# A change to a kernel

A Trainium2 kernel in Tile for eight cores. Each change is traced through the code before it is run; then its result is given, and at the end why.

## The inputs

From the reference program:

~~~python
kernel_name = 'mk_conv_preact_d2_conv_nhwc64_f3f681'
_drawn_inputs = setup_float32
def setup_float32(seed: int = 0):
    np.random.seed(seed)
    _w = jnp.asarray
    def _rec_inputs():
        import jax
        import jax.numpy as jnp
        _gk = jax.random.key(0)
        x = -0.000125 + 0.9999 * jax.random.normal(jax.random.fold_in(_gk, 1), (8, 256, 256, 64), jnp.float32)
        return x
    x = _rec_inputs()
    def _L0_conv_setup():
        import jax, jax.numpy as jnp
        import numpy as np
        N, R, C_IN, C_OUT, MODES = (8, 256, 64, 64, 16)
        key = jax.random.key(0)
        k1, k2, k3, k4, k5 = jax.random.split(key, 5)
        std = 1.0 / (C_IN * C_OUT) * np.sqrt(2.0)
        return {'X': jax.random.normal(k1, (N, R, R, C_IN), dtype=jnp.float32), 'W_res': jax.random.normal(k2, (C_IN, C_OUT), dtype=jnp.float32) / np.sqrt(C_IN), 'b_res': jax.random.normal(k3, (C_OUT,), dtype=jnp.float32) * 0.01, 'fw0': jax.random.normal(k4, (C_IN, C_OUT, MODES, MODES, 2), dtype=jnp.float32) * std, 'fw1': jax.random.normal(k5, (C_IN, C_OUT, MODES, MODES, 2), dtype=jnp.float32) * std}
    _L0_conv_all = _L0_conv_setup()
    _L0_conv_in = {k: v for k, v in _L0_conv_all.items() if k in ('W_res', 'b_res', 'fw0', 'fw1', )}
    del _L0_conv_all
    def _L1_conv_setup():
        import jax, jax.numpy as jnp
        import numpy as np
        M0F, M0B, M1 = (16, 16, 17)
        key = jax.random.key(0)
        k1, k2, k3 = jax.random.split(key, 3)
        X = jax.random.normal(k1, (16, 128, 128, 64), dtype=jnp.float32)
        kernel_re = jax.random.uniform(k2, (32, 17, 64, 64), dtype=jnp.float32)
        kernel_im = jax.random.uniform(k3, (32, 17, 64, 64), dtype=jnp.float32)
        return {'X': X, 'kernel_re': kernel_re, 'kernel_im': kernel_im}
    _L1_conv_all = _L1_conv_setup()
    _L1_conv_in = {k: v for k, v in _L1_conv_all.items() if k in ('kernel_re', 'kernel_im', )}
    del _L1_conv_all
    return {
        "x": x,
        "L0_conv_W_res": _L0_conv_in["W_res"],
        "L0_conv_b_res": _L0_conv_in["b_res"],
        "L0_conv_fw0": _L0_conv_in["fw0"],
        "L0_conv_fw1": _L0_conv_in["fw1"],
        "L1_conv_kernel_re": _L1_conv_in["kernel_re"],
        "L1_conv_kernel_im": _L1_conv_in["kernel_im"],
    }
def setup_float32(seed=0):
    import zlib
    import numpy as np
    out = dict(_drawn_inputs(seed))
    spreads = {}
    factors = {'L0_conv_b_res': 8.0, 'L0_conv_fw0': 64.0, 'L0_conv_fw1': 64.0}
    for name, (base, spread) in spreads.items():
        noise = np.random.default_rng([zlib.crc32(name.encode()), seed]).standard_normal(out[name].shape)
        drawn = base * np.exp(spread * noise) if base else spread * noise
        out[name] = jnp.asarray(drawn.astype(out[name].dtype))
    for name, factor in factors.items():
        out[name] = (out[name] * factor).astype(out[name].dtype)
    return out
def setup_inputs():
    return {k: jnp.asarray(v).astype(jnp.bfloat16) for k, v in setup_float32(0).items()}
~~~

## The kernel

This version passes the check below.

~~~python
import numpy as np
import ml_dtypes
from concourse import mybir, bass
from concourse.libnrt import PhysicalAddress, get_dma_mask_from_physical, logical_to_physical_core_id
G8 = [list(range(8))]
BF = mybir.dt.bfloat16
F32 = mybir.dt.float32
I32 = mybir.dt.int32
NLAND = 4
ALU = mybir.AluOpType
ACT = mybir.ActivationFunctionType
TH = 2.0 * np.pi / 256.0
NK = 17
POS = [ky // 2 if ky % 2 == 0 else 9 + ky // 2 for ky in range(NK)]
N_TOT = 65536.0
def input_shard_spec():
    e = ("core_a", "core_b", "hbm")
    return {
        "x": ("core_a", ("core_b", "hbm"), None, None),
        "L0_conv_fw0": (None, None, e, None, None),
        "L0_conv_fw1": (None, None, e, None, None),
        "L1_conv_kernel_re": (e, None, None, None),
        "L1_conv_kernel_im": (e, None, None, None),
    }
def _consts():
    p = np.arange(128)
    wp = np.arange(128)
    ky = np.arange(NK)
    g = np.zeros((128, 2, 3, NK))
    for wh in range(2):
        ph = TH * np.outer(wh * 128 + wp, ky)
        g[:, wh, 0] = np.sin(ph)
        g[:, wh, 1] = np.cos(ph)
        g[:, wh, 2] = -np.sin(ph)
    g2 = np.zeros((128, 128))
    for k in range(NK):
        al = (1.0 if k == 0 else 2.0) / N_TOT
        g2[2 * POS[k]] = al * np.cos(TH * k * wp)
        g2[2 * POS[k] + 1] = -al * np.sin(TH * k * wp)
    eye = np.eye(64)
    z = np.zeros((64, 64))
    mI = np.eye(128)
    mT = np.block([[z, -eye], [eye, z]])
    mD = np.block([[eye, z], [z, -eye]])
    mS = np.block([[z, eye], [eye, z]])
    sh = np.concatenate([g.reshape(128, -1), g2, mI, mT.T, mD.T, mS.T], axis=1)
    cores = []
    fcores = []
    for r in range(8):
        q, grp = r % 4, r // 4
        h = p // 2
        wh = p % 2
        H = 64 * q + h
        f1 = np.zeros((128, 2, NK, 2))
        for k in range(NK):
            for w_ in range(2):
                m = (wh == w_)
                f1[m, w_, k, 0] = np.cos(TH * k * H[m])
                f1[m, w_, k, 1] = np.sin(TH * k * H[m])
        inv = []
        for layer in range(2):
            I1 = np.zeros((128, 128))
            for par in range(2):
                sg = np.where((wh == 1) & (par == 1), -1.0, 1.0)
                for d in range(8):
                    for s in range(4):
                        if layer == 0:
                            kx = [2 * d, 2 * d + 1, 2 * d - 16, 2 * d - 15][s]
                        else:
                            e = 4 * d + s
                            kx = e if e < 16 else e - 32
                        row = par * 64 + (d * 4 + s) * 2
                        I1[row] = sg * np.cos(TH * kx * H)
                        I1[row + 1] = -sg * np.sin(TH * kx * H)
            inv.append(I1)
        a1 = (mI.T, mT.T) if r < 4 else (mD.T, mS.T)
        cores.append(np.concatenate([f1.reshape(128, -1), inv[0], inv[1], a1[0], a1[1]], axis=1))
        f = np.zeros((128, 8))
        f[:, grp] = 1.0
        if r == 0:
            f[:64, 2:4] = -N_TOT
            f[64:, 4:6] = -N_TOT
            f[:, 6] = N_TOT
        fcores.append(f)
    pm = ((p[:, None] % 64) // 2 == (p[None, :] % 64) // 2) / 131072.0
    sgn = np.where(p % 2 == 1, -1.0, 1.0).reshape(128, 1)
    fsh = np.concatenate([pm, np.eye(128), sgn], axis=1)
    bf = ml_dtypes.bfloat16
    return (sh.astype(bf), np.concatenate(cores, 0).astype(bf),
            fsh.astype(np.float32), np.concatenate(fcores, 0).astype(np.float32))
def kernel(tc, ins, outs):
    nc = tc.nc
    x, out = ins["x"], outs[0]
    c_sh, c_co, c_fs, c_fc = _consts()
    d_sh = nc.inline_tensor(c_sh, name="c_sh")
    d_co = nc.inline_tensor(c_co, name="c_co")
    d_fs = nc.inline_tensor(c_fs, name="c_fs")
    d_fc = nc.inline_tensor(c_fc, name="c_fc")
    from contextlib import ExitStack
    with ExitStack() as es:
        sb = es.enter_context(tc.sbuf_pool(name="sb", bufs=1))
        xp = es.enter_context(tc.sbuf_pool(name="xp", bufs=3))
        X = [None] * 4
        sh = sb.tile([128, c_sh.shape[1]], BF, name="sh")
        co = sb.tile([128, c_co.shape[1]], BF, name="co")
        fs = sb.tile([128, c_fs.shape[1]], F32, name="fs")
        fc = sb.tile([128, c_fc.shape[1]], F32, name="fc")
        Gm = sh[:, 0:102].rearrange("p (a f) -> p a f", a=2)
        G2 = sh[0:34, 102:230]
        cI, cT, cD, cS = [sh[:, 230 + 128 * i:230 + 128 * (i + 1)] for i in range(4)]
        F1 = co[:, 0:68]
        I1 = [co[:, 68 + 128 * i:68 + 128 * (i + 1)] for i in range(2)]
        L1m = [co[:, 324 + 128 * i:324 + 128 * (i + 1)] for i in range(2)]
        Pm = fs[:, 0:128]
        idf = fs[:, 128:256]
        sgn = fs[0:34, 256:257]
        gmask = fc[:, 0:2]
        dcm = fc[:, 2:6].rearrange("p (t s) -> p t s", t=2)
        ident = cI
        nc.scalar.dma_start(out=sh[:], in_=d_sh[:, :])
        X[0] = xp.tile([128, 128, 64], BF, name="X", tag="X")
        x0src = x[0].rearrange("h (a w) c -> (h a) w c", a=2)
        for i in range(4):
            nc.sync.dma_start(out=X[0][:, 32 * i:32 * i + 32, :], in_=x0src[:, 32 * i:32 * i + 32, :])
        pid_a = nc.scalar.partition_id()
        pid = nc.sync.partition_id()
        nc.scalar.dma_start(out=co[:], in_=d_co[bass.ds(pid_a * 128, 128), :])
        nc.scalar.dma_start(out=fs[:], in_=d_fs[:, :])
        nc.scalar.dma_start(out=fc[:], in_=d_fc[bass.ds(pid_a * 128, 128), :])
        Wp0 = sb.tile([128, 2, NK, 2, 64], BF, name="Wp0")
        KT = sb.tile([128, 2, NK, 2, 64], BF, name="KT")
        Wb = sb.tile([65, 128], BF, name="Wb")
        Wd = sb.tile([128, 2, 64], BF, name="Wd")
        dcr = sb.tile([65, 8], BF, name="dcr")
        Zr = sb.tile([34, 2, 8, 4, 2, 64], BF, name="Zr")
        wk = es.enter_context(tc.sbuf_pool(name="wk", bufs=1))
        wk2 = es.enter_context(tc.sbuf_pool(name="wk2", bufs=2))
        sm = es.enter_context(tc.psum_pool(name="sm", bufs=6))
        gpp = es.enter_context(tc.psum_pool(name="gpp", bufs=1))
        dmp = gpp.tile([128, 512], F32, name="dmp", tag="dmp")
        es.enter_context(tc.manual_schedule())
        NOSYNC = mybir.DependencyInfo(mybir.DependencyClass.Sync, mybir.DependencyReason.DATA)
        gate = {}
        def xload(u, dep=None, parts=range(4)):
            src = x[u].rearrange("h (a w) c -> (h a) w c", a=2)
            for i in parts:
                d = nc.sync.dma_start(out=X[u][:, 32 * i:32 * i + 32, :], in_=src[:, 32 * i:32 * i + 32, :])
                if dep is not None:
                    tc.add_manual_dep(d.ins, dep.ins.name, NOSYNC, reason="gate")
        def evac(i, o, a):
            if i % 2:
                nc.vector.tensor_copy(o, a)
            else:
                nc.scalar.copy(o, a)
        def fl(ap):
            return ap.rearrange("p a b -> p (a b)")
        wsb_es = ExitStack()
        wsb = wsb_es.enter_context(tc.sbuf_pool(name="wsb", bufs=1))
        wt = {}
        def wload():
            nc.sync.dma_start(out=Wb[0:64, 0:64], in_=ins["L0_conv_W_res"][:, :])
            nc.sync.dma_start(out=Wb[64:65, 0:64], in_=ins["L0_conv_b_res"].rearrange("(a c) -> a c", a=1))
            nc.sync.dma_start(out=Wd[0:64, 0, :], in_=ins["L0_conv_W_res"][:, :])
            nc.sync.dma_start(out=Wd[64:128, 1, :], in_=ins["L0_conv_W_res"][:, :])
            for a in range(2):
                Nt = wsb.tile([128, 4100], BF, name="Nt%d" % a)
                wt[a] = Nt
                src = ins["L0_conv_fw%d" % a].rearrange("i o j k r -> i (o j k r)")
                nc.sync.dma_start(out=Nt[0:64, 1:4097], in_=src)
                nc.sync.dma_start(out=Nt[64:128, 0:4096], in_=src)
            Kn = wsb.tile([128, 2 * NK, 2, 64], BF, name="Kn")
            wt["K"] = Kn
            for ri, nm in enumerate(("re", "im")):
                kv = ins["L1_conv_kernel_" + nm].rearrange("(a b) y i j -> b i a y j", a=2)
                for b in range(2):
                    for a in range(2):
                        nc.sync.dma_start(out=Kn[64 * b:64 * b + 64, a * NK:(a + 1) * NK, ri, :], in_=kv[b, :, a])
        def wrepack():
            nc.vector.memset(Wp0[:, :, 16], 0.0)
            nc.vector.memset(dcr[:], 0.0)
            nc.vector.tensor_copy(dcr[64:65, 0:2], fc[64:65, 6:7].to_broadcast([1, 2]))
            for a in range(2):
                v = wt[a][:, 1:4097].rearrange("p (o j k r) -> p o j k r", o=64, j=2, k=16)[:, :, :, :, 0]
                for j in range(2):
                    (nc.vector.tensor_copy if a else nc.scalar.copy)(Wp0[:, a, 0:16, j, :].rearrange("p k o -> p o k"), v[:, :, j, :])
        def wprep():
            yield ("wait", 20.0)
            KTv = KT[:].rearrange("p a k b i -> p (a k) (b i)")
            for n0 in range(0, 34, 8):
                nn = min(8, 34 - n0)
                pt = sm.tile([128, 8, 128], BF, name="pt", tag="sm")
                for n in range(nn):
                    nc.tensor.transpose(pt[:, n, :], wt["K"][:, n0 + n, :, :].rearrange("p r j -> p (r j)"), ident)
                evac(n0 // 8, KTv[:, n0:n0 + nn, :], pt[:, 0:nn, :])
                yield ("pe", 0.6)
            wsb_es.close()
            gate["land"] = es.enter_context(tc.sbuf_pool(name="lp", bufs=NLAND))
        def gram(u, gp, t):
            for j in range(8):
                i = 8 * t + j
                ch = fl(X[u][:, 2 * i:2 * i + 2, :])
                nc.tensor.matmul(gp[:], ch, ch, start=(i == 0), stop=(i == 63))
        def xtr(u, xT, t):
            pt = sm.tile([128, 8, 128], BF, name="xtp", tag="sm")
            for j in range(8):
                i = 8 * t + j
                nc.tensor.transpose(pt[:, j, :], fl(X[u][:, 2 * i:2 * i + 2, :]), ident)
            evac(t, xT[:, 8 * t:8 * t + 8, :], pt[:])
        def fwd(u, layer, gp):
            Xu = X[u]
            yield ("acq", "A")
            A = wk.tile([128, 68, 64], BF, name="A", tag="A")
            st = wk2.tile([128, 2], F32, name="st", tag="st")
            for i, c0 in enumerate(range(0, 64, 7)):
                n = min(7, 64 - c0)
                ps = sm.tile([128, 7, 68], F32, name="fps", tag="sm")
                for o_ in range(n):
                    nc.tensor.matmul(ps[:, o_, :], Xu[:, :, c0 + o_], F1, start=True, stop=True)
                evac(i, A[:, :, c0:c0 + n], ps[:, 0:n, :].rearrange("p c j -> p j c"))
                if c0 == 0:
                    gj = wk.tile([128, 128], F32, name="gj", tag="gj")
                    nc.vector.scalar_tensor_tensor(gj[:], gp[:], 1.0, idf, ALU.mult, ALU.mult, accum_out=st[:, 1:2])
                yield ("pe", 0.068 * n)
            yield ("rel", "G")
            yield ("wait", 0.7)
            S1 = wk2.tile([128, 8, 104], F32, name="S1", tag="S1")
            S1v = S1[:, :, 0:102].bitcast(BF).rearrange("p d (j f) -> p d j f", j=4)
            for t in range(2):
                pp = sm.tile([128, 9, 51], F32, name="pp", tag="sm")
                for k in range(9):
                    for wh in range(2):
                        j = wh * 34 + 2 * (8 * t + k)
                        nc.tensor.matmul(pp[:, k, :], fl(A[:, j:j + 2, :]), Gm[:, wh, :], start=(wh == 0), stop=(wh == 1))
                cp = nc.scalar.copy if t else nc.vector.tensor_copy
                if t == 0:
                    nc.vector.tensor_copy(st[:, 0:1], pp[:, 0, 17:18])
                    nc.vector.tensor_copy(S1[:, :, 102:104], st[:].unsqueeze(1).to_broadcast([128, 8, 2]))
                if layer == 0:
                    d0, e0 = (4 * t, 4 - 4 * t)
                    cp(S1v[:, d0:d0 + 4, 0:2, :].rearrange("p d j f -> p d (j f)"), pp[:, 0:8, :].rearrange("p (d j) f -> p d (j f)", j=2))
                    cp(S1v[:, e0:e0 + 4, 2:4, :], pp[:, 8:0:-1, :].rearrange("p (d j) f -> p d j f", j=2))
                else:
                    d0, e0 = (2 * t, 6 - 2 * t)
                    cp(S1v[:, d0:d0 + 2, :, :].rearrange("p d j f -> p d (j f)"), pp[:, 0:8, :].rearrange("p (d j) f -> p d (j f)", j=4))
                    cp(S1v[:, e0:e0 + 2, :, :], pp[:, 8:0:-1, :].rearrange("p (d j) f -> p d j f", j=4))
                yield ("pe", 0.6)
            yield ("rel", "A")
            yield ("acq", "R")
            R = wk2.tile([128, 8, 104], F32, name="R", tag="R")
            with tc.collective(replica_groups=G8, shared_outs=[R[:]], sems=1) as cc:
                (recv,) = cc.sems
                inc = cc.remote_dma_broadcast_einops(R[:], S1[:], remote_sem=recv, rearrange="R p S f -> S p R f")
                w = cc.wait_inc(recv, inc, acquire=[R[:]])
            gate[("R", u, layer)] = (R, w)
        def rsqrt(y, v):
            bits = wk.tile([128, 2], I32, name="bits", tag="bits")
            t = wk.tile([128, 2], F32, name="nt", tag="nt")
            hv = wk.tile([128, 2], F32, name="hv", tag="hv")
            nc.vector.tensor_scalar(bits[:], v[:].bitcast(I32), 1, None, ALU.logical_shift_right)
            nc.vector.tensor_scalar(y[:].bitcast(I32), bits[:], -1, 0x5F3759DF, ALU.mult, ALU.add)
            nc.vector.tensor_scalar(hv[:], v[:], -0.5, None, ALU.mult)
            for _ in range(2):
                nc.vector.tensor_tensor(t[:], y[:], y[:], ALU.mult)
                nc.vector.tensor_tensor(t[:], t[:], hv[:], ALU.mult)
                nc.vector.scalar_tensor_tensor(y[:], t[:], 1.5, y[:], ALU.add, ALU.mult)
        def mix(u, layer):
            R, _ = gate[("R", u, layer)]
            Rf = R[:, :, 102:104].rearrange("p (s r) f -> p s r f", s=2)
            stp = sm.tile([128, 2, 2], F32, name="stp", tag="sm")
            for r in range(4):
                nc.tensor.matmul(stp[:], Pm, Rf[:, :, r, :], start=(r == 0), stop=(r == 3))
            ms = wk.tile([128, 2, 2], F32, name="ms", tag="ms")
            v = wk.tile([128, 2], F32, name="v", tag="v")
            r_ = wk.tile([128, 2], F32, name="r_", tag="r_")
            ng = wk.tile([128, 2, 2], F32, name="ng", tag="ng")
            nc.vector.tensor_copy(ms[:], stp[:])
            nc.vector.tensor_tensor(v[:], ms[:, :, 0], ms[:, :, 0], ALU.mult)
            nc.vector.tensor_tensor(v[:], ms[:, :, 1], v[:], ALU.subtract)
            nc.vector.tensor_scalar(v[:], v[:], 0.0, 1e-5, ALU.max, ALU.add)
            rsqrt(r_, v)
            nc.vector.tensor_tensor(ng[:], dcm, ms[:, :, 0].unsqueeze(1).to_broadcast([128, 2, 2]), ALU.mult)
            up = sm.tile([128, 2, 4, 34], F32, name="up", tag="sm")
            Rv = R[:, :, 0:102].bitcast(BF).rearrange("p (s r) (j f) -> p s r j f", s=2, j=4)
            if layer == 0:
                grp = [(slice(0, 2), cI, cT), (slice(2, 4), cD, cS)]
            else:
                grp = [(slice(0, 4), L1m[0], L1m[1])]
            for sl, m1, m2 in grp:
                n = 0
                for m, f0 in ((m1, 17), (m2, 0)):
                    for r in range(4):
                        nc.tensor.matmul(up[:, :, sl, :], m, Rv[:, :, r, sl, f0:f0 + 34], start=(n == 0), stop=(n == 7))
                        n += 1
            yield ("pe", 1.2)
            yield ("rel", "R")
            Ub = wk2.tile([128, 2, NK, 2, 2, 2], BF, name="Ub", tag="Ub")
            for s in range(2):
                for a in range(2):
                    o = Ub[:, a, :, :, :, s].rearrange("p k b t -> p b t k")
                    i_ = up[:, s, 2 * a:2 * a + 2, :].rearrange("p b (t k) -> p b t k", t=2)
                    if a:
                        nc.vector.tensor_scalar(o, i_, r_[:, s:s + 1], None, ALU.mult)
                    else:
                        nc.scalar.activation(o, i_, ACT.Copy, scale=r_[:, s:s + 1])
            dcv = wk.tile([128, 2, 2], F32, name="dcv", tag="dcv")
            udc = up[:, :, 0, :].rearrange("p s (t k) -> p t s k", t=2)[:, :, :, 0]
            rb = r_[:].unsqueeze(1).to_broadcast([128, 2, 2])
            nc.vector.tensor_tensor(dcv[:], udc, ng[:], ALU.add)
            nc.vector.tensor_tensor(Ub[:, 0, 0, 0, :, :], dcv[:], rb, ALU.mult)
            W2 = None
            if layer == 0:
                nc.vector.tensor_tensor(dcr[0:64, 0:4].rearrange("p (t s) -> p t s", t=2), ng[0:64], r_[0:64].unsqueeze(1).to_broadcast([64, 2, 2]), ALU.mult)
                ro = wk.tile([128, 2], F32, name="ro", tag="ro")
                ro1 = wk.tile([128, 1], F32, name="ro1", tag="ro1")
                nc.vector.scalar_tensor_tensor(ro[:], r_[:], 1.0, gmask, ALU.mult, ALU.mult, accum_out=ro1[:])
                W2 = wk2.tile([128, 2, 64], BF, name="W2", tag="W2")
                nc.vector.tensor_scalar(W2[:], Wd[:], ro1[:], None, ALU.mult)
                gate[("W2", u)] = W2
            yield ("wait", 1.5)
            zp = sm.tile([128, 2, NK, 2, 2, 2], F32, name="zp", tag="sm")
            for a in range(2):
                for ky in range(NK):
                    wl = (KT if layer else Wp0)[:, a, ky, :, :].rearrange("p b o -> p (b o)")
                    dc = layer == 0 and a == 0 and ky == 0
                    rhs = Ub[:, a, ky, :, :, :].rearrange("p b t s -> p (b t s)")
                    zo = zp[:, a, POS[ky], :, :, :].rearrange("p b t s -> p (b t s)")
                    nc.tensor.matmul(zo, wl, rhs, start=True, stop=not dc)
                    if dc:
                        nc.tensor.matmul(zo, Wb[:], dcr[:], start=False, stop=True)
            yield ("pe", 1.2)
            Z = wk2.tile([128, 2, 2, 2, NK, 2], BF, name="Zs", tag="Zs")
            for b in range(2):
                pr = slice(64 * b, 64 * b + 64)
                zi = zp[pr, :, :, b, :, :].rearrange("p a k t s -> p s (a k) t")
                zo = Z[pr].rearrange("p s v a k t -> p s v (a k) t")
                for s in range(2):
                    evac(b, zo[:, s, 0, :, :], zi[:, s, :, :])
                evac(b, zo[:, :, 1, :, 0], zi[:, :, :, 1])
                evac(b, zo[:, :, 1, :, 1], zi[:, :, :, 0])
            yield ("wait", 1.0)
            zt = sm.tile([34, 2, 2, 2, 128], BF, name="zt", tag="sm")
            for s in range(2):
                for a in range(2):
                    for v_ in range(2):
                        nc.tensor.transpose(zt[:, v_, s, a, :], Z[:, s, v_, a, :, :].rearrange("p k t -> p (k t)"), ident)
            yield ("pe", 0.5)
            S2 = wk.tile([34, 2, 4, 4, 2, 64], BF, name="S2", tag="S2")
            zti = zt[:].rearrange("p v s a (b c) -> p v (s a b) c", b=2)
            nc.scalar.copy(S2[:, :, 0, :, 0, :], zti[:, 0])
            nc.vector.tensor_scalar(S2[:, :, 0, :, 1, :], zti[:, 1], sgn, None, ALU.mult)
            S2v = S2[:].rearrange("p s q j r c -> p s q (j r c)")
            for q_ in range(1, 4):
                for s_ in range(2):
                    (nc.scalar.copy if (q_, s_) in ((1, 0), (3, 1)) else nc.vector.tensor_copy)(S2v[:, s_, q_, :], S2v[:, s_, 0, :])
            S2v = S2v.rearrange("p s q f -> p (s q) f")
            yield ("acq", "Z")
            with tc.collective(replica_groups=G8, shared_outs=[Zr[:]], sems=1) as cc:
                (recv,) = cc.sems
                inc = 0
                for par, (p0, p1) in enumerate(((0, 18), (18, 34))):
                    inc += cc.remote_dma_broadcast_einops(
                        Zr[p0:p1, par].rearrange("p r j i c -> p r (j i c)"), S2v[p0:p1],
                        remote_sem=recv, rearrange="R p S f -> S p R f")
                gate[("Z", u, layer)] = cc.wait_inc(recv, inc, acquire=[Zr[:]])
            yield ("wait", 5.5)
        def inverse(u):
            yield ("acq", "B")
            B = wk.tile([128, 64, 128], BF, name="B", tag="B")
            lw = Zr[:].rearrange("p a r j i c -> p (a r j i) c")
            for t in range(16):
                ps = sm.tile([128, 4, 128], F32, name="ips", tag="sm")
                for j in range(4):
                    nc.tensor.matmul(ps[:, j, :], lw[:, :, 4 * t + j], G2, start=True, stop=True)
                evac(t, B[:, 4 * t:4 * t + 4, :], ps[:])
                yield ("pe", 0.3)
            yield ("rel", "Z")
            yield ("wait", 1.2)
            gate["B"] = B
        def unit(u):
            if u > 0:
                yield ("acq", "X")
                X[u] = xp.tile([128, 128, 64], BF, name="X", tag="X")
                if u == 1:
                    xload(u, None, range(2))
                key = ("R", 0, 0) if u == 1 else (("Z", 0, 0) if u == 2 else ("Z", 1, 0))
                while key not in gate:
                    yield ("poll", 0.5)
                dep = gate[key]
                xload(u, dep[1] if u == 1 else dep, range(2, 4) if u == 1 else range(4))
                yield ("wait", 6.0 if u == 1 else 10.0)
            else:
                yield ("wait", 9.0)
            yield ("acq", "G")
            gp = gpp.tile([128, 128], F32, name="gp", tag="gp")
            if u == 0:
                yield ("acq", "T")
                xT = wk.tile([128, 64, 128], BF, name="xT", tag="xT")
            for t in range(8):
                gram(u, gp, t)
                if u == 0:
                    xtr(u, xT, t)
                yield ("pe", 0.6)
            yield from fwd(u, 0, gp)
            if u == 0:
                wrepack()
            yield ("wait", 4.5)
            if u > 0:
                yield ("acq", "T")
                xT = wk.tile([128, 64, 128], BF, name="xT", tag="xT")
                for t in range(8):
                    xtr(u, xT, t)
                    yield ("pe", 0.6)
            yield from mix(u, 0)
            yield from inverse(u)
            yield ("acq", "G")
            B = gate["B"]
            gp = gpp.tile([128, 128], F32, name="gp", tag="gp")
            W2 = fl(gate[("W2", u)][:])
            for c in range(16):
                ps = sm.tile([128, 512], F32, name="mps", tag="sm")
                nc.tensor.matmul(ps[:], I1[0], B[:, :, 8 * c:8 * c + 8].rearrange("p c w -> p w c"), start=True, stop=False)
                for j in range(4):
                    nc.tensor.matmul(ps[:, 128 * j:128 * j + 128], xT[:, 4 * c + j, :], W2, start=False, stop=(j == 3))
                tmp = wk2.tile([128, 512], BF, name="tmp", tag="tmp", bufs=4)
                nc.scalar.activation(tmp[:], ps[:], ACT.Silu)
                xs = fl(X[u][:, 8 * c:8 * c + 8, :])
                nc.vector.tensor_tensor(xs, xs, tmp[:], ALU.add)
                yield ("pe", 0.55)
                if c >= 5 and c % 2 == 1:
                    gram(u, gp, c // 2 - 2)
                    yield ("pe", 0.55)
            yield ("rel", "B")
            yield ("rel", "T")
            for t in (6, 7):
                gram(u, gp, t)
                yield ("pe", 0.6)
            yield from fwd(u, 1, gp)
            yield ("wait", 4.5)
            yield from mix(u, 1)
            yield from inverse(u)
            B = gate["B"]
            for c in range(16):
                xs = fl(X[u][:, 8 * c:8 * c + 8, :])
                ps = sm.tile([128, 512], F32, name="mps", tag="sm")
                pe_add = c % 2 == 1
                nc.tensor.matmul(ps[:], I1[1], B[:, :, 8 * c:8 * c + 8].rearrange("p c w -> p w c"), start=True, stop=not pe_add)
                if pe_add:
                    nc.tensor.matmul(ps[:], ident, xs, start=False, stop=True)
                    nc.scalar.copy(xs, ps[:])
                else:
                    nc.vector.tensor_tensor(xs, xs, ps[:], ALU.add)
                done[u] += 1
                yield ("pe", 0.4)
            yield ("rel", "B")
        done = [0] * 4
        def gather():
            for u in range(4):
                for ch in range(16):
                    while done[u] <= ch:
                        yield ("poll", 0.5)
                    gather_chunk(u, ch)
                    yield ("wait", 2.95)
                yield ("rel", "X")
        def gather_chunk(u, ch):
            land = gate["land"].tile([128, 7, 512], BF, name="land", tag="land")
            src = fl(X[u][:, 8 * ch:8 * ch + 8, :])
            with tc.collective(replica_groups=G8, shared_outs=[land[:]], sems=1, stream="g", alternate_barrier_sems=True) as cc:
                (recv,) = cc.sems
                for arm in tc.SwitchCoreId([mybir.EngineType.Pool], n=128):
                    rank = arm.logical % 8
                    base = arm.logical - rank
                    phys = lambda r: logical_to_physical_core_id(base + r, arm.node_id_4, trn_type="TRN2")
                    root = phys(0)
                    if rank == 0:
                        cc.wait_entry_barrier(synchronizes=[land[:]])
                        tot = sum(bin(get_dma_mask_from_physical(phys(r), root)).count("1") for r in range(1, 8))
                        cc.wait_inc(recv, tot, acquire=[land[:]])
                    else:
                        pa = PhysicalAddress.from_phys(root, node_id=arm.node_id_4)
                        cc.remote_dma(land[:, rank - 1, :], src, remote_sem=recv, pid=pa.pnc, routing_id=pa.rid,
                                      dma_engine_mask=get_dma_mask_from_physical(arm.pa.phys, root))
            c0 = 512 * ch
            o0 = out[u].rearrange("(q h) (a w) c -> (h a) q (w c)", q=4, a=2)[:, :, c0:c0 + 512]
            o1 = out[4 + u].rearrange("(q h) (a w) c -> (h a) q (w c)", q=4, a=2)[:, :, c0:c0 + 512]
            with tc.If(pid == 0):
                nc.sync.dma_start(out=o0[:, 0, :], in_=src)
                nc.sync.dma_start(out=o0[:, 1:4, :], in_=land[:, 0:3, :])
                nc.sync.dma_start(out=o1, in_=land[:, 3:7, :])
        nc.gpsimd.memset(Zr[:], 0.0)
        nc.gpsimd.memset(Wb[:], 0.0)
        nc.gpsimd.memset(Wd[:], 0.0)
        wload()
        free = {"A": 1, "R": 2, "Z": 1, "B": 1, "T": 1, "G": 1, "X": 2}
        streams = [[gather(), 0.0, None], [unit(0), 0.0, None], [wprep(), 0.0, None]] + [[unit(u), 0.0, None] for u in (1, 2, 3)]
        t = 0.0
        while streams:
            pick = None
            for s in streams:
                if s[2] is not None:
                    if free[s[2]] == 0:
                        continue
                if s[1] <= t + 1e-9:
                    pick = s
                    break
            if pick is None:
                nxt = min(s[1] for s in streams if (s[2] is None or free[s[2]] > 0))
                while t < min(nxt, 85.0) - 0.15:
                    nc.tensor.matmul(dmp[:], ident, sh[:, 0:512], start=True, stop=True)
                    t += 0.25
                t = max(t, nxt)
                continue
            if pick[2] is not None:
                free[pick[2]] -= 1
                pick[2] = None
            try:
                k, a = next(pick[0])
            except StopIteration:
                streams.remove(pick)
                continue
            if k == "pe":
                t += a
            elif k in ("wait", "poll"):
                pick[1] = t + a
            elif k == "acq":
                pick[2] = a
            elif k == "rel":
                free[a] += 1
~~~

## The check

Each version is built for the chip and then run in the instruction-level simulator with its race detector on. The run must end, and the outputs must be finite and agree with the reference within bounds. A version can fail by a data race, a semaphore race, a deadlock, NaN or inf, wrong values, a read of memory that it has not written, or a refusal by the build. The simulator fills memory that was never written with NaN and refuses most reads of bytes that still belong to an earlier tile. Tile gives a tile its slot at its first write; tiles of one tag take their slots in the order in which the code first writes them, while other ready work may be reordered; a deadlock over slots is found when the kernel is built. The race detector takes semaphore waits and drains, with what follows from them, as order. Queue order serves between TensorE's matmuls and transposes, except in the row-tile case below; on another engine it does not order a compute instruction's write after an earlier compute instruction's read, whatever the distance. It also counts as data races, when nothing orders them, two engines on one PSUM bank and 32-partition quadrant, reads included; two matmuls from different row tiles of one tiling mode into one bank and quadrant; and two Pool instructions in which different Q7 cores both read or both write the same 16 partitions, the cores being counted from each operand's start partition. A wait on an engine's compute instruction covers its earlier compute instructions. Most reads of SBUF or PSUM bytes last written under another tensor's name are refused, padding included.

## Change 1, to the kernel above

~~~diff
--- before.py
+++ after.py
@@ -6,7 +6,7 @@
 BF = mybir.dt.bfloat16
 F32 = mybir.dt.float32
 I32 = mybir.dt.int32
-NLAND = 4
+NLAND = 3
 ALU = mybir.AluOpType
 ACT = mybir.ActivationFunctionType
 TH = 2.0 * np.pi / 256.0
@@ -117,6 +117,8 @@
         gmask = fc[:, 0:2]
         dcm = fc[:, 2:6].rearrange("p (t s) -> p t s", t=2)
         ident = cI
+        zz = sb.tile([128, 512], BF, name="zz")
+        nc.vector.memset(zz[:], 0.0)
         nc.scalar.dma_start(out=sh[:], in_=d_sh[:, :])
         X[0] = xp.tile([128, 128, 64], BF, name="X", tag="X")
         x0src = x[0].rearrange("h (a w) c -> (h a) w c", a=2)
@@ -209,7 +211,7 @@
         def fwd(u, layer, gp):
             Xu = X[u]
             yield ("acq", "A")
-            A = wk.tile([128, 68, 64], BF, name="A", tag="A")
+            A = wk2.tile([128, 68, 64], BF, name="A", tag="A")
             st = wk2.tile([128, 2], F32, name="st", tag="st")
             for i, c0 in enumerate(range(0, 64, 7)):
                 n = min(7, 64 - c0)
@@ -265,15 +267,13 @@
                 nc.vector.scalar_tensor_tensor(y[:], t[:], 1.5, y[:], ALU.add, ALU.mult)
         def mix(u, layer):
             R, _ = gate[("R", u, layer)]
-            Rf = R[:, :, 102:104].rearrange("p (s r) f -> p s r f", s=2)
-            stp = sm.tile([128, 2, 2], F32, name="stp", tag="sm")
-            for r in range(4):
-                nc.tensor.matmul(stp[:], Pm, Rf[:, :, r, :], start=(r == 0), stop=(r == 3))
+            stp = sm.tile([128, 8, 2], F32, name="stp", tag="sm")
+            nc.tensor.matmul(stp[:], Pm, R[:, :, 102:104], start=True, stop=True)
             ms = wk.tile([128, 2, 2], F32, name="ms", tag="ms")
             v = wk.tile([128, 2], F32, name="v", tag="v")
             r_ = wk.tile([128, 2], F32, name="r_", tag="r_")
             ng = wk.tile([128, 2, 2], F32, name="ng", tag="ng")
-            nc.vector.tensor_copy(ms[:], stp[:])
+            nc.vector.tensor_reduce(ms[:], stp[:].rearrange("p (s r) f -> p s f r", s=2), mybir.AxisListType.X, ALU.add)
             nc.vector.tensor_tensor(v[:], ms[:, :, 0], ms[:, :, 0], ALU.mult)
             nc.vector.tensor_tensor(v[:], ms[:, :, 1], v[:], ALU.subtract)
             nc.vector.tensor_scalar(v[:], v[:], 0.0, 1e-5, ALU.max, ALU.add)
@@ -318,8 +318,8 @@
                 gate[("W2", u)] = W2
             yield ("wait", 1.5)
             zp = sm.tile([128, 2, NK, 2, 2, 2], F32, name="zp", tag="sm")
-            for a in range(2):
-                for ky in range(NK):
+            for a, ky in [(a, ky) for a in (0, 1) for ky in range(NK) if a + ky > 0] + [(0, 0)]:
+                if True:
                     wl = (KT if layer else Wp0)[:, a, ky, :, :].rearrange("p b o -> p (b o)")
                     dc = layer == 0 and a == 0 and ky == 0
                     rhs = Ub[:, a, ky, :, :, :].rearrange("p b t s -> p (b t s)")
@@ -374,7 +374,7 @@
                 evac(t, B[:, 4 * t:4 * t + 4, :], ps[:])
                 yield ("pe", 0.3)
             yield ("rel", "Z")
-            yield ("wait", 1.2)
+            yield ("wait", 0.5)
             gate["B"] = B
         def unit(u):
             if u > 0:
@@ -389,27 +389,23 @@
                 xload(u, dep[1] if u == 1 else dep, range(2, 4) if u == 1 else range(4))
                 yield ("wait", 6.0 if u == 1 else 10.0)
             else:
-                yield ("wait", 9.0)
+                yield ("wait", 3.4)
             yield ("acq", "G")
             gp = gpp.tile([128, 128], F32, name="gp", tag="gp")
-            if u == 0:
-                yield ("acq", "T")
-                xT = wk.tile([128, 64, 128], BF, name="xT", tag="xT")
             for t in range(8):
                 gram(u, gp, t)
-                if u == 0:
-                    xtr(u, xT, t)
                 yield ("pe", 0.6)
             yield from fwd(u, 0, gp)
             if u == 0:
                 wrepack()
-            yield ("wait", 4.5)
-            if u > 0:
-                yield ("acq", "T")
-                xT = wk.tile([128, 64, 128], BF, name="xT", tag="xT")
-                for t in range(8):
-                    xtr(u, xT, t)
-                    yield ("pe", 0.6)
+            t_e1 = now[0]
+            yield ("acq", "T")
+            xT = wk.tile([128, 64, 128], BF, name="xT", tag="xT")
+            for t in range(8):
+                xtr(u, xT, t)
+                yield ("pe", 0.55)
+            if now[0] < t_e1 + 4.5:
+                yield ("wait", t_e1 + 4.5 - now[0])
             yield from mix(u, 0)
             yield from inverse(u)
             yield ("acq", "G")
@@ -455,45 +451,48 @@
         done = [0] * 4
         def gather():
             for u in range(4):
-                for ch in range(16):
-                    while done[u] <= ch:
+                for ch in range(8):
+                    while done[u] < 2 * ch + 2:
                         yield ("poll", 0.5)
                     gather_chunk(u, ch)
-                    yield ("wait", 2.95)
+                    yield ("wait", 5.8)
                 yield ("rel", "X")
         def gather_chunk(u, ch):
-            land = gate["land"].tile([128, 7, 512], BF, name="land", tag="land")
-            src = fl(X[u][:, 8 * ch:8 * ch + 8, :])
-            with tc.collective(replica_groups=G8, shared_outs=[land[:]], sems=1, stream="g", alternate_barrier_sems=True) as cc:
-                (recv,) = cc.sems
+            lands = [gate["land"].tile([128, 7, 512], BF, name="land%d" % i, tag="land%d" % i) for i in range(2)]
+            srcs = [fl(X[u][:, 16 * ch + 8 * i:16 * ch + 8 * i + 8, :]) for i in range(2)]
+            with tc.collective(replica_groups=G8, shared_outs=[l[:] for l in lands], sems=2, stream="g", alternate_barrier_sems=True) as cc:
                 for arm in tc.SwitchCoreId([mybir.EngineType.Pool], n=128):
                     rank = arm.logical % 8
                     base = arm.logical - rank
                     phys = lambda r: logical_to_physical_core_id(base + r, arm.node_id_4, trn_type="TRN2")
                     root = phys(0)
                     if rank == 0:
-                        cc.wait_entry_barrier(synchronizes=[land[:]])
+                        cc.wait_entry_barrier(synchronizes=[l[:] for l in lands])
                         tot = sum(bin(get_dma_mask_from_physical(phys(r), root)).count("1") for r in range(1, 8))
-                        cc.wait_inc(recv, tot, acquire=[land[:]])
+                        for i in range(2):
+                            cc.wait_inc(cc.sems[i], tot, acquire=[lands[i][:]])
                     else:
                         pa = PhysicalAddress.from_phys(root, node_id=arm.node_id_4)
-                        cc.remote_dma(land[:, rank - 1, :], src, remote_sem=recv, pid=pa.pnc, routing_id=pa.rid,
-                                      dma_engine_mask=get_dma_mask_from_physical(arm.pa.phys, root))
-            c0 = 512 * ch
-            o0 = out[u].rearrange("(q h) (a w) c -> (h a) q (w c)", q=4, a=2)[:, :, c0:c0 + 512]
-            o1 = out[4 + u].rearrange("(q h) (a w) c -> (h a) q (w c)", q=4, a=2)[:, :, c0:c0 + 512]
+                        for i in range(2):
+                            cc.remote_dma(lands[i][:, rank - 1, :], srcs[i], remote_sem=cc.sems[i], pid=pa.pnc, routing_id=pa.rid,
+                                          dma_engine_mask=get_dma_mask_from_physical(arm.pa.phys, root))
             with tc.If(pid == 0):
-                nc.sync.dma_start(out=o0[:, 0, :], in_=src)
-                nc.sync.dma_start(out=o0[:, 1:4, :], in_=land[:, 0:3, :])
-                nc.sync.dma_start(out=o1, in_=land[:, 3:7, :])
-        nc.gpsimd.memset(Zr[:], 0.0)
+                for i in range(2):
+                    c0 = 1024 * ch + 512 * i
+                    o0 = out[u].rearrange("(q h) (a w) c -> (h a) q (w c)", q=4, a=2)[:, :, c0:c0 + 512]
+                    o1 = out[4 + u].rearrange("(q h) (a w) c -> (h a) q (w c)", q=4, a=2)[:, :, c0:c0 + 512]
+                    nc.sync.dma_start(out=o0[:, 0, :], in_=srcs[i])
+                    nc.sync.dma_start(out=o0[:, 1:4, :], in_=lands[i][:, 0:3, :])
+                    nc.sync.dma_start(out=o1, in_=lands[i][:, 3:7, :])
         nc.gpsimd.memset(Wb[:], 0.0)
         nc.gpsimd.memset(Wd[:], 0.0)
         wload()
-        free = {"A": 1, "R": 2, "Z": 1, "B": 1, "T": 1, "G": 1, "X": 2}
+        free = {"A": 2, "R": 2, "Z": 1, "B": 1, "T": 1, "G": 1, "X": 2}
         streams = [[gather(), 0.0, None], [unit(0), 0.0, None], [wprep(), 0.0, None]] + [[unit(u), 0.0, None] for u in (1, 2, 3)]
         t = 0.0
+        now = [0.0]
         while streams:
+            now[0] = t
             pick = None
             for s in streams:
                 if s[2] is not None:
@@ -505,7 +504,7 @@
             if pick is None:
                 nxt = min(s[1] for s in streams if (s[2] is None or free[s[2]] > 0))
                 while t < min(nxt, 85.0) - 0.15:
-                    nc.tensor.matmul(dmp[:], ident, sh[:, 0:512], start=True, stop=True)
+                    nc.tensor.matmul(dmp[:], zz[:, 0:128], zz[:, 0:512], start=True, stop=True)
                     t += 0.25
                 t = max(t, nxt)
                 continue
~~~

### Trace

1. The hunks in order:
- `NLAND` goes 4 to 3 (`lp` pool).
- New SBUF tile `zz`, [128,512] BF, with a VectorE memset.
- `A` moves from `wk` (1 buffer) to `wk2` (2).
- `stp` becomes [128,8,2] from one matmul, and a `tensor_reduce` makes `ms`.
- The `zp` loop puts (a,ky)=(0,0) last.
- The `inverse` wait becomes 0.5.
- In `unit`, the `xT` transposes move after `fwd` for every unit, timed with `now`.
- `gather` runs 8 chunks with two `land` tags and two semaphores.
- `nc.gpsimd.memset(Zr[:], 0.0)` is removed.
- `free["A"]` is 2, and `now` is set in the driver.
- The filler matmul reads `zz`.

2. Space, first the `sb` pool, padded to 32 bytes per partition: sh 1504, co 1184, fs 1056, fc 32, zz 1024, Wp0 8704, KT 8704, Wb 256, Wd 256, dcr 32, Zr 16384. The sum is 39136. `xp` is 3 x 16384 = 49152.
`wk`: xT 16384, B 16384, S2 8192, gj 512, ten small tiles 320, giving 41792.
`wk2`: A 17408, st 64, S1 6656, R 6656, Ub 1088, W2 512, Zs 1088, tmp 4096, giving 37568.
`lp`: 2 tags x 3 x 7168 = 43008, opened after `wsb_es.close()` frees 25104.
The total is 210656. The Trainium skill's SBUF page gives about 208 KiB usable, so about 2,200 bytes remain. It fits, narrowly.

3. PSUM: `sm` has 6 banks, and `gpp` has the tags dmp and gp, so 8. `stp` is 64 bytes per partition, inside one bank. Bank use is unchanged.

4. `stp`: is the sum the same? `R[:, :, 102:104]` is [128,8,2], with index 8 = (s r), s=2, r=4. The rearranged input is [128,2,2,4] as p s f r; reducing X leaves [128,2,2] = p s f, the shape of `ms`. The old code summed r in PSUM; now VectorE sums r in fp32. There is one PSUM input and an SBUF output, which is legal.

5. `zp`: with (0,0) last, the pair `start=True, stop=False` then `Wb`/`dcr` with `start=False` is adjacent. Could another group clear its bits in between? No: the 33 other matmuls come earlier, and their data is not erased by a bit clear. Iteration 1 is (0,1), a middle one (1,0), the last (0,0). Each writes its own 8 columns. Values are kept.

6. `A` with two slots: two units may hold "A" at once; `free["A"]` is 2 and `wk2` has bufs=2, so they agree. Could the resource counts lock? A holder of G needs A; a holder of A needs only time until `("rel", "A")`; a holder of B needs G; a holder of Z needs B. T is taken while R is held, but at most two units are active through X=2, R is 2, and T is released before `fwd(u, 1, gp)`. No cycle forms.

7. `now` is assigned before the loop calls `next`, so the closure finds it. The `xT` readers in the layer-0 output loop follow its evacuations. `X[u]` is modified only after `xtr` in trace order. `zz` is written before the filler matmul reads it; stationary [128,128] and moving [128,512] are legal.

8. `gather`: ch=0 needs done 2 and covers rows 0:16; ch=3 needs 8 and covers 48:64; ch=7 needs 16 and covers 112:128. Each land receives seven writes, index `rank - 1` from 0 to 6, on its own semaphore, with its own `wait_inc(cc.sems[i], tot, ...)`. Output columns are 1024*ch+512*i, last 7680 to 8192. Coverage is full. How the collective's barriers are emitted is not printed, so no claim is made there.

9. `Zr`: who writes its bytes now? The shape is [34,2,8,4,2,64]. The remaining writer is the broadcast over `((0, 18), (18, 34))`, with destination `Zr[p0:p1, par]`. For par=0 this covers partitions 0..17, plane 0; for par=1, partitions 18..33, plane 1. Not covered are `Zr[0:18, 1]` and `Zr[18:34, 0]`, each 8 KiB per partition. `POS` agrees: nine even ky fill rows 0..17, eight odd ky rows 18..33. The removed memset gave those two blocks their zeros.

10. Is the unwritten half ever read? `inverse` builds `lw = Zr[:].rearrange("p a r j i c -> p (a r j i) c")` and passes `lw[:, :, 4 * t + j]`: 34 partitions by 128 columns, column = a*64 + (r j i). For t=0, j=0, columns 64..127 on partitions 0..17 come from plane 1, which nothing wrote. The same holds at t=8 and t=15. `G2 = sh[0:34, 102:230]` contracts all 34 rows, so no slice leaves them out.

11. Could something else fill those bytes? `acquire=[Zr[:]]` and `shared_outs=[Zr[:]]` name the whole tile but move no data. `Zr` sits in `sb` with bufs=1, and no other tile shares its slot. `zz` is a different tile, and no other printed line writes `Zr`. The two sends of each collective address the same two blocks in every unit and layer, so nothing fills the gap later.

12. Consequence: the first `ips` matmul of unit 0, layer 0, loads never-written bytes, which the simulator holds as NaN. Any NaN there would pass through the contraction into half of the output partitions of `ps`, then to B and the result. It is certain on every schedule.

13. Weighing: the space margin is tight but positive, and the gather rewrite, the reorderings and the reduction hold on the printed lines. The decisive fault is the missing zero fill of `Zr`, met at the first `inverse`. The forecast is a failure by reading memory never written, with NaN as its visible form.

Verdict before the run: it reads memory that it has not written, or goes out of bounds (chance of passing: 4 in 100).

### Result

The version read memory that it had not written, or went out of bounds.

~~~text
concourse.bass_interp.WorkerFailure: Worker process crashed during simulation: 1 (exit code 1), 4 (exit code 1), 5 (exit code 1), 6 (exit code 1), 7 (exit code 1), 8 (exit code 1)
Worker 1 raised RuntimeError: Attempt to read data for sbuf tensor Zr_124 (id: 17) accessed memory that's partially uninitialized
(The other workers' errors are in this exception's `raised`, and on stderr.)
~~~

## Trying a fix

Steps 9 to 12 found this fault: the message's `Zr_124` is the tile `Zr`, and "partially uninitialized" fits `Zr[0:18, 1]` and `Zr[18:34, 0]`, which `inverse` reads on all 34 partitions after the `Zr` memset was removed. Restoring that one line supplies both zero blocks.

~~~diff
--- before.py
+++ after.py
@@ -485,4 +485,5 @@
                     nc.sync.dma_start(out=o0[:, 1:4, :], in_=lands[i][:, 0:3, :])
                     nc.sync.dma_start(out=o1, in_=lands[i][:, 3:7, :])
+        nc.gpsimd.memset(Zr[:], 0.0)
         nc.gpsimd.memset(Wb[:], 0.0)
         nc.gpsimd.memset(Wd[:], 0.0)
~~~

The memset covers both planes on all 34 partitions before the first broadcast, and later broadcasts leave the two zero blocks alone. `shared_outs=[Zr[:]]` orders peers' writes after it, as in the passing kernel. No space is added, so about 2,200 bytes stay free. The remaining risk is a fault behind the first read of `Zr`, most likely in the two-semaphore gather, which the failed run may never have reached. Chance of passing: 86 in 100.

The patched version passed the check.

The run confirms the cause: with `nc.gpsimd.memset(Zr[:], 0.0)` back, the check passes and no second fault shows. The patch cures the fault. It gives up one line of the change, the removal of that memset, and keeps the rest. The passing run exercised the other hunks together and tested none of them alone. The patched version was not run on a chip.

## Why change 1 failed

The rule that decides the case, that memory must be written before it is read, comes from the check and the message. Before the change the deleted memset met it: its zeros separated the two parities in one contraction, and since every send writes only the other two blocks, they lasted through all units.

A chip could give wrong values too (not run), depending on what those bytes held. `G2` has nonzero rows for both parities, so whatever lay in those bytes would be added into `B`.

The trace in hindsight. The forecast of the failure was right. Steps 9 and 10 decided it, and both hold.

Step 12 is false in "half of the output partitions of `ps`": columns 0 to 63 contract unwritten partitions 18 to 33 and columns 64 to 127 unwritten 0 to 17, so all 128 are touched. Step 13 is false in "with NaN as its visible form": the read itself was refused. Step 2's "frees 25104" omits padding: 2 x 8224 + 8704 is 25152; its total of 210656 stands. Step 6 is false in "at most two units are active through X=2": `unit(0)` takes no X, so units 0, 1 and 2 can be active together. Its conclusion still holds: X is asked for first, with nothing else held. The other resources are always taken in the order R, T, Z, B, G, A, and R is asked for only when none of these is held.

Step 1 is false in that the `xT` transposes "move after `fwd` for every unit": only those of unit 0 do. Those of units 1 to 3 already came after `fwd`, and they move only ahead of the wait.

Step 8 left the barriers open. The patched version keeps the space budget, gather, `zp` order and reduction and passes with them, which settles those doubts in the simulator only.

To carry over. When a change removes a memset, list the blocks that the remaining writers fill and compare them with every range that later instructions read; here the zeros were operands that separated the two parities, not mere initialization.
